# Attention layer: one pool of three PSUM banks, assigned at build time, shared by row-max matmuls and filler units

A Trainium2 kernel in raw Bass, reviewed for correctness before it was run.

## The reference

~~~python
import numpy as np
import jax
import jax.numpy as jnp
def _softmax(x, axis=-1):
    return jax.nn.softmax(x, axis=axis)
def _gelu(x):
    return jax.nn.gelu(x, approximate=True)
def _silu(x):
    return jax.nn.silu(x)
def _sigmoid(x):
    return jax.nn.sigmoid(x)
def _layernorm(x, axis=-1, eps=1e-5):
    m = jnp.mean(x, axis=axis, keepdims=True)
    v = jnp.var(x, axis=axis, keepdims=True)
    return (x - m) / jnp.sqrt(v + eps)
def _scatter_add(tgt, idx, src, axis=0):
    return tgt.at[idx].add(src)
def _segment_sum(src, seg, n):
    return jax.ops.segment_sum(src, seg, n)
kernel_name = 'mk_conv_seq_d2_conv_nchw512_101b3e'
def setup_inputs(seed: int = 0):
    np.random.seed(seed)
    _w = jnp.asarray
    def _rec_inputs():
        import jax
        import jax.numpy as jnp
        _gk = jax.random.key(seed)
        x = -0.0002928 + 1 * jax.random.normal(jax.random.fold_in(_gk, 1), (8, 512, 32, 32), jnp.float32)
        return x
    x = _rec_inputs()
    def _L0_conv_setup():
        import jax, jax.numpy as jnp
        import numpy as np
        NUM_HEADS = 8
        HEAD_DIM = 64
        GROUPS = 32
        EPS = 1e-05
        def _group_norm(x, w, b):
            B, C, H, W = x.shape
            xg = x.reshape(B, GROUPS, C // GROUPS, H, W)
            mu = xg.mean(axis=(2, 3, 4), keepdims=True)
            var = xg.var(axis=(2, 3, 4), keepdims=True)
            xn = ((xg - mu) * jax.lax.rsqrt(var + EPS)).reshape(B, C, H, W)
            return xn * w[None, :, None, None] + b[None, :, None, None]
        key = jax.random.key(seed)
        ks = jax.random.split(key, 7)
        B, C, H, W = (8, 512, 32, 32)
        x = jax.random.normal(ks[0], (B, C, H, W), dtype=jnp.float32)
        gn_w = jnp.ones((C,), dtype=jnp.float32)
        gn_b = jnp.zeros((C,), dtype=jnp.float32)
        qkv_w = jax.random.normal(ks[1], (3 * C, C), dtype=jnp.float32) * (1.0 / np.sqrt(C))
        qkv_b = jnp.zeros((3 * C,), dtype=jnp.float32)
        proj_w = jax.random.normal(ks[2], (C, C), dtype=jnp.float32) * (1.0 / np.sqrt(C))
        proj_b = jnp.zeros((C,), dtype=jnp.float32)
        return {'x': x, 'gn_w': gn_w, 'gn_b': gn_b, 'qkv_w': qkv_w, 'qkv_b': qkv_b, 'proj_w': proj_w, 'proj_b': proj_b}
    _L0_conv_all = _L0_conv_setup()
    _L0_conv_in = {k: v for k, v in _L0_conv_all.items() if k in ('gn_w', 'gn_b', 'qkv_w', 'qkv_b', 'proj_w', 'proj_b', )}
    del _L0_conv_all
    def _L1_conv_setup():
        import jax, jax.numpy as jnp
        import numpy as np
        K_TOP = 256
        LN_EPS = 1e-05
        def _layer_norm(x, w, b, eps=LN_EPS):
            m = x.mean(-1, keepdims=True)
            v = x.var(-1, keepdims=True)
            return (x - m) / jnp.sqrt(v + eps) * w + b
        key = jax.random.key(seed)
        ks = jax.random.split(key, 5)
        B, C, H, W = (16, 512, 48, 48)
        s = 1.0 / np.sqrt(C)
        x = jax.random.normal(ks[0], (B, C, H, W), jnp.float32)
        wq = jax.random.normal(ks[1], (C, C), jnp.float32) * s
        wk = jax.random.normal(ks[2], (C, C), jnp.float32) * s
        wv = jax.random.normal(ks[3], (C, C), jnp.float32) * s
        wo = jax.random.normal(ks[4], (C, C), jnp.float32) * s
        ln_w = jnp.ones((C,), jnp.float32)
        ln_b = jnp.zeros((C,), jnp.float32)
        return {'x': x, 'wq': wq, 'wk': wk, 'wv': wv, 'wo': wo, 'ln_w': ln_w, 'ln_b': ln_b}
    _L1_conv_all = _L1_conv_setup()
    _L1_conv_in = {k: v for k, v in _L1_conv_all.items() if k in ('wq', 'wk', 'wv', 'wo', 'ln_w', 'ln_b', )}
    del _L1_conv_all
    return {
        "x": x,
        "L0_conv_gn_w": _L0_conv_in["gn_w"],
        "L0_conv_gn_b": _L0_conv_in["gn_b"],
        "L0_conv_qkv_w": _L0_conv_in["qkv_w"],
        "L0_conv_qkv_b": _L0_conv_in["qkv_b"],
        "L0_conv_proj_w": _L0_conv_in["proj_w"],
        "L0_conv_proj_b": _L0_conv_in["proj_b"],
        "L1_conv_wq": _L1_conv_in["wq"],
        "L1_conv_wk": _L1_conv_in["wk"],
        "L1_conv_wv": _L1_conv_in["wv"],
        "L1_conv_wo": _L1_conv_in["wo"],
        "L1_conv_ln_w": _L1_conv_in["ln_w"],
        "L1_conv_ln_b": _L1_conv_in["ln_b"],
    }
def reference(x, L0_conv_gn_w, L0_conv_gn_b, L0_conv_qkv_w, L0_conv_qkv_b, L0_conv_proj_w, L0_conv_proj_b, L1_conv_wq, L1_conv_wk, L1_conv_wv, L1_conv_wo, L1_conv_ln_w, L1_conv_ln_b):
    import jax
    import jax.numpy as jnp
    def _L0_conv_ref(x, gn_w, gn_b, qkv_w, qkv_b, proj_w, proj_b):
        import jax, jax.numpy as jnp
        import numpy as np
        NUM_HEADS = 8
        HEAD_DIM = 64
        GROUPS = 32
        EPS = 1e-05
        def _group_norm(x, w, b):
            B, C, H, W = x.shape
            xg = x.reshape(B, GROUPS, C // GROUPS, H, W)
            mu = xg.mean(axis=(2, 3, 4), keepdims=True)
            var = xg.var(axis=(2, 3, 4), keepdims=True)
            xn = ((xg - mu) * jax.lax.rsqrt(var + EPS)).reshape(B, C, H, W)
            return xn * w[None, :, None, None] + b[None, :, None, None]
        B, C, H, W = x.shape
        N = H * W
        h = _group_norm(x, gn_w, gn_b)
        hf = h.reshape(B, C, N)
        qkv = jnp.einsum('oc,bcn->bon', qkv_w, hf) + qkv_b[None, :, None]
        qkv = qkv.reshape(B, 3, NUM_HEADS, HEAD_DIM, N)
        q, k, v = (qkv[:, 0], qkv[:, 1], qkv[:, 2])
        attn = jnp.einsum('bhdi,bhdj->bhij', q, k) * HEAD_DIM ** (-0.5)
        attn = jax.nn.softmax(attn, axis=-1)
        out = jnp.einsum('bhij,bhdj->bhdi', attn, v)
        out = out.reshape(B, C, N)
        out = jnp.einsum('oc,bcn->bon', proj_w, out) + proj_b[None, :, None]
        return x + out.reshape(B, C, H, W)
    def _L1_conv_ref(x, wq, wk, wv, wo, ln_w, ln_b):
        import jax, jax.numpy as jnp
        import numpy as np
        K_TOP = 256
        LN_EPS = 1e-05
        def _layer_norm(x, w, b, eps=LN_EPS):
            m = x.mean(-1, keepdims=True)
            v = x.var(-1, keepdims=True)
            return (x - m) / jnp.sqrt(v + eps) * w + b
        B, C, H, W = x.shape
        N = H * W
        k_actual = min(K_TOP, N)
        scale = C ** (-0.5)
        xf = x.reshape(B, C, N)
        q = jnp.einsum('oc,bcn->bon', wq, xf)
        kk = jnp.einsum('oc,bcn->bon', wk, xf)
        v = jnp.einsum('oc,bcn->bon', wv, xf)
        importance = jnp.nan_to_num(jnp.sum(xf * xf, axis=1), nan=0.0, posinf=0.0, neginf=0.0)
        _, topk_idx = jax.lax.top_k(importance, k_actual)
        idx = topk_idx[:, None, :]
        q_sel = jnp.take_along_axis(q, jnp.broadcast_to(idx, (B, C, k_actual)), axis=2).transpose(0, 2, 1)
        k_sel = jnp.take_along_axis(kk, jnp.broadcast_to(idx, (B, C, k_actual)), axis=2).transpose(0, 2, 1)
        v_sel = jnpp_take = jnp.take_along_axis(v, jnp.broadcast_to(idx, (B, C, k_actual)), axis=2).transpose(0, 2, 1)
        q_sel = _layer_norm(q_sel, ln_w, ln_b)
        k_sel = _layer_norm(k_sel, ln_w, ln_b)
        attn = jnp.einsum('bic,bjc->bij', q_sel, k_sel) * scale
        attn = jnp.nan_to_num(attn, nan=0.0, posinf=0.0, neginf=0.0)
        attn = jnp.clip(attn, -80.0, 80.0)
        attn = jax.nn.softmax(attn, axis=-1)
        attn = jnp.nan_to_num(attn, nan=0.0, posinf=0.0, neginf=0.0)
        attended = jnp.einsum('bij,bjc->bic', attn, v_sel)
        bi = jnp.arange(B)[:, None, None]
        ci = jnp.arange(C)[None, :, None]
        out = v.at[bi, ci, idx].set(attended.transpose(0, 2, 1))
        out = jnp.einsum('oc,bcn->bon', wo, out).reshape(B, C, H, W)
        return x + out
    def _gn(v, G=32, eps=1e-5):
        B_, C_, H_, W_ = v.shape
        g = v.reshape(B_, G, C_ // G, H_, W_)
        m = jnp.mean(g, axis=(2, 3, 4), keepdims=True)
        s = jnp.var(g, axis=(2, 3, 4), keepdims=True)
        return ((g - m) / jnp.sqrt(s + eps)).reshape(v.shape)
    def _ln_c(v, eps=1e-6):
        m = jnp.mean(v, axis=1, keepdims=True)
        s = jnp.var(v, axis=1, keepdims=True)
        return (v - m) / jnp.sqrt(s + eps)
    def _ln_t(v, eps=1e-5):
        m = jnp.mean(v, axis=-1, keepdims=True)
        s = jnp.var(v, axis=-1, keepdims=True)
        return (v - m) / jnp.sqrt(s + eps)
    def _to_tokens(v):
        B_, C_, H_, W_ = v.shape
        return v.reshape(B_, C_, H_ * W_).transpose(0, 2, 1)
    def _from_tokens(t, like):
        B_, C_, H_, W_ = like.shape
        return t.transpose(0, 2, 1).reshape(B_, C_, H_, W_)
    x = _L0_conv_ref(x, L0_conv_gn_w, L0_conv_gn_b, L0_conv_qkv_w, L0_conv_qkv_b, L0_conv_proj_w, L0_conv_proj_b)
    x = _L1_conv_ref(x, L1_conv_wq, L1_conv_wk, L1_conv_wv, L1_conv_wo, L1_conv_ln_w, L1_conv_ln_b)
    return x
_drawn_inputs = setup_inputs
def setup_inputs(seed=0):
    import zlib
    import numpy as np
    out = dict(_drawn_inputs(seed))
    spreads = {'L0_conv_gn_w': (1.0, 0.2),
     'L0_conv_gn_b': (0.0, 0.1),
     'L0_conv_qkv_b': (0.0, 0.1),
     'L0_conv_proj_b': (0.0, 0.1),
     'L1_conv_ln_w': (1.0, 0.6),
     'L1_conv_ln_b': (0.0, 0.8)}
    factors = {}
    for name, (base, spread) in spreads.items():
        noise = np.random.default_rng([zlib.crc32(name.encode()), seed]).standard_normal(out[name].shape)
        drawn = base * np.exp(spread * noise) if base else spread * noise
        out[name] = jnp.asarray(drawn.astype(out[name].dtype))
    for name, factor in factors.items():
        out[name] = (out[name] * factor).astype(out[name].dtype)
    return out
~~~

## The kernel before

This version passed the check below.

Parts that the change does not touch are left out, as marked.

~~~python
from contextlib import ExitStack
import numpy as np
import concourse.bass as bass
from concourse import mybir
ALU = mybir.AluOpType
ACT = mybir.ActivationFunctionType
F32 = mybir.dt.float32
F32R = mybir.dt.float32r
AX_X = mybir.AxisListType.X
P = 128
HALF = 512
BATCH, C, N = 8, 512, 1024
CT = C // P
NT = N // P
HEADS, HD = 8, 64
PAIRS = HEADS // 2
GROUP = C // 32
GN_EPS = 1e-5
ATT_SCALE = HD ** -0.5
class Count:
    def __init__(self, keys, step=1):
        self.value = {k: (n + 1) * step for n, k in enumerate(keys)}
        assert len(self.value) == len(keys)
    def __call__(self, key):
        return self.value[key]
ALL_HEADS, ALL_PAIRS = BATCH * HEADS, BATCH * PAIRS
STEPS = NT
TILES = ALL_HEADS * STEPS
PROLOGUE = [("g", 0, 0), ("g", 0, 1), ("k", 0, 0), ("k", 0, 1), ("q", 0, 0), ("q", 0, 1), ("v", 0, 0), ("v", 0, 1),
            ("vt", 0, 0), ("vt", 0, 1)]
EPILOGUE = [("o", BATCH - 1, t, i) for t in range(CT) for i in range(2)]
HALF_UNITS = (0, 1)
def begins(k0, k1, q0, q1, v0, v1, vt0, vt1, whole=()):
    begin = {("k", 0): k0, ("k", 1): k1, ("q", 0): q0, ("q", 1): q1, ("v", 0): v0, ("v", 1): v1}
    return {**{u: (s, u in whole) for u, s in begin.items()}, ("vt", 0): vt0, ("vt", 1): vt1}
PAIR_STEPS = (begins(0, 1, 6, 8, 2, 3, 3, 5, whole=(("k", 0), ("k", 1), ("v", 0), ("q", 1))),
              begins(1, 3, 5, 8, 10, 12, 12, 14),
              begins(0, 3, 6, 8, 10, 12, 12, 14),
              begins(2, 4, 6, 8, 10, 12, 12, 14))
def parts_by_step():
    at = {}
    def put(h, s, u, parts=HALF_UNITS):
        at.setdefault((h, s), []).append((u, parts))
    def spread(h, s, u):
        put(h, s, u, (0,))
        put(h + (s + 1) // STEPS, (s + 1) % STEPS, u, (1,))
    for g in range(ALL_PAIRS):
        a, b, n, b0 = 2 * g, 2 * g + 1, g + 1, g // PAIRS
# ... lines 49 to 57 left out
        for name, i in (("k", 0), ("k", 1), ("q", 0), ("q", 1), ("v", 0), ("v", 1)):
            at_step, whole = begin[name, i]
            (put if whole else spread)(a + at_step // STEPS, at_step % STEPS, (name, n, i))
        for i in range(2):
            at_step = begin["vt", i]
            put(a + at_step // STEPS, at_step % STEPS, ("vt", n, i))
        if kind == 2 and b0 + 1 < BATCH:
            put(a, 2, ("g", b0 + 1, 0))
            put(a, 5, ("g", b0 + 1, 1))
    return at
PARTS = parts_by_step()
UNITS = {at: [u for u, parts in us if 1 in parts] for at, us in PARTS.items()}
UNIT_ORDER = PROLOGUE + [u for h in range(ALL_HEADS) for s in range(STEPS) for u in UNITS.get((h, s), [])] + EPILOGUE
def piece_of(u):
    return ("o", u[1], u[2]) if u[0] == "o" else (u[0], u[1])
def piece_index(piece):
    return "vqko".index(piece[0]) * PAIRS + piece[-1] % PAIRS
PIECES = list(dict.fromkeys(piece_of(u) for u in UNIT_ORDER if u[0] in "vkqo" and u[0] != "vt"))
W_SLOTS = 2
FRESH = [m for m, piece in enumerate(PIECES) if piece_index(piece) not in map(piece_index, PIECES[:m])]
EARLY = 5
V_ORDER = [u for u in UNIT_ORDER if u[0] == "v"]
V_BEFORE = {u: w[1:] for w, u in zip(V_ORDER, V_ORDER[1:])}
def last_unit(piece):
    return (*piece, 1)
AHEAD = 3
def max_tile(h, s):
    if s < AHEAD:
        return h, NT - AHEAD + s
    return (h + 1, s - AHEAD) if h + 1 < ALL_HEADS else None
def before(h, s):
    return (h, s - 1) if s else (h - 1, STEPS - 1)
def q_slot(h):
    return h % 3
def k_slot(h):
    return h % 4
def attention_layer(nc, x, w_pieces, bias_half, bias_v, bias_o, gn_wb, x1, consts):
    ident, gmat, s_const = consts
    with ExitStack() as ctx:
        def sb(name, shape, dt=F32):
            return ctx.enter_context(nc.sbuf_tensor(name, shape, dt))
        def sem(name):
            return ctx.enter_context(nc.semaphore(name))
        wh = sb("w_high", [P, W_SLOTS, CT * P], F32R)
        wl = sb("w_low", [P, W_SLOTS, CT * P], F32R)
        xs = sb("x_tiles", [P, CT, N])
        hh = sb("h_high", [P, CT, N], F32R)
        hl = sb("h_low", [P, CT, N], F32R)
        k1 = sb("k_high_low", [P, 4, N], F32R)
        k2 = sb("k_high_one", [P, 4, N], F32R)
        q1 = sb("q_high_high", [P, 3, N], F32R)
        q2 = sb("q_low_max", [P, 3, N], F32R)
        v1 = sb("v_high", [P, 2, NT, 3, HD], F32R)
        v2 = sb("v_low", [P, 2, NT, 3, HD], F32R)
        ph = sb("p_high", [P, 2, N], F32R)
        pl = sb("p_low", [P, 2, N], F32R)
        p32 = sb("p_full", [P, 2, N])
        nd = sb("num_den", [P, 2, N])
        on = sb("o_normed", [P, N])
        oh = sb("o_high", [P, PAIRS, N], F32R)
        ol = sb("o_low", [P, PAIRS, N], F32R)
        v32 = sb("v_full", [P, HALF])
        mcol = sb("row_max", [P, 2, 2, NT])
        mtop = sb("row_max_top", [P, 2, NT], F32R)
        bh = sb("bias_qk", [HD, 3 * HEADS])
        par = sb("columns", [P, 4, CT])
        bv, bo, gn_w, gn_b = (par[:, i, :] for i in range(4))
        bst = sb("bn_parts", [P, 2, 6])
        mv = sb("mean_var", [P, CT, 2])
        carry = sb("carry", [P, 1])
        gs = sb("gn_small", [P, 9, CT])
        dcol = sb("den_columns", [P, 2, NT])
        rcol = sb("rec_columns", [P, 2, NT])
        rrow = nc.dram_tensor("rec_rows", [2, N], F32).ap()
        w_split = nc.dram_tensor("w_split", [4 * PAIRS, 2, P, CT * P], F32).ap()
        ring = ctx.enter_context(nc.psum_tensor("ring", [P, 2, N], F32))
        pmax = ctx.enter_context(nc.psum_tensor("pmax", [P, HALF], F32))
        pv = ctx.enter_context(nc.psum_tensor("pv", [P, HALF], F32))
        fill2 = ctx.enter_context(nc.psum_tensor("fill", [P, 2, HALF], F32))
        s_unit, s_sc, s_max, s_phu, s_plu = (sem(n) for n in ("s_unit", "s_sc", "s_max", "s_phu", "s_plu"))
        s_ph, s_p32, s_kqh, s_v32, s_vh, s_nd, s_oh, s_hh, s_rawh = (
            sem(n) for n in ("s_ph", "s_p32", "s_kqh", "s_v32", "s_vh", "s_nd", "s_oh", "s_hh", "s_rawh"))
        s_mtop = sem("s_mtop")
        s_mrow = [sem(f"s_mrow{i}") for i in range(2)]
        s_pl, s_mx, s_kql, s_vl, s_x1, s_rec, s_bn, s_mv, s_gst, s_gab, s_h32, s_dset, s_rawl = (
            sem(n) for n in ("s_pl", "s_mx", "s_kql", "s_vl", "s_x1", "s_rec", "s_bn", "s_mv", "s_gst", "s_gab",
                             "s_h32", "s_dset", "s_rawl"))
        s_on, s_ol, s_hl, s_rstd = (sem(n) for n in ("s_on", "s_ol", "s_hl", "s_rstd"))
        s_raw = [sem(f"s_raw{i}") for i in range(EARLY + 2)]
        s_split = [sem(f"s_split{i}") for i in range(EARLY + 2)]
        s_pset, s_f32 = sem("s_pset"), sem("s_f32")
        s_w = [sem(f"s_w{i}") for i in range(W_SLOTS)]
        s_twin = {(kind, i): sem(f"s_twin_{kind}{i}") for kind in "kq" for i in range(2)}
        s_dcol, s_rrow, s_rb = ([sem(f"{n}{a}") for a in range(2)] for n in ("s_dcol", "s_rrow", "s_rb"))
        s_xin = [sem(f"s_xin{i}") for i in range(CT)]
        s_xout = [sem(f"s_xout{i}") for i in range(CT)]
        s_par = sem("s_par")
        unit = Count(UNIT_ORDER)
        kq = Count([u for u in UNIT_ORDER if u[0] in ("k", "q")])
        vv = Count([u for u in UNIT_ORDER if u[0] == "v"])
        vt = Count([u for u in UNIT_ORDER if u[0] == "vt"])
        oo = Count([u for u in UNIT_ORDER if u[0] == "o"])
        bn2 = Count([(b, t, i) for b in range(BATCH) for t in range(CT) for i in range(2)])
        bt = Count([(b, t) for b in range(BATCH) for t in range(CT)])
        gst = Count([(b, w) for b in range(BATCH) for w in ("dev", "mean", "sq", "esum", "var", "ws", "bs")])
        in_turn = []
        for b in range(BATCH):
            in_turn += ([("r", b - 2)] if b > 1 else []) + [("x", b)]
        xin = Count(in_turn + [("r", BATCH - 2), ("r", BATCH - 1)], 16)
        xout = Count(list(range(BATCH)), 16)
        def fill_of(u):
            return fill2[:, UNIT_ORDER.index(u) % 2, :]
        h32 = Count([(0, 0)] + [(b, t) for b in range(1, BATCH) for t in range(CT)])
        def place(w):
            if w < W_SLOTS:
                return on[:, w * HALF:(w + 1) * HALF], wh[:, w, :], wl[:, w, :]
            if w < EARLY:
                a, cols = (w - W_SLOTS) // 2, slice((w % 2) * HALF, (w % 2 + 1) * HALF)
                return nd[:, a, cols], ph[:, a, cols], pl[:, a, cols]
            i = (w - EARLY) % 2
            return (xs[:, 2 * i, 0:HALF], xs[:, 2 * i, HALF:N].bitcast(F32R), xs[:, 2 * i + 1, 0:HALF].bitcast(F32R))
        def place_use(w):
            return (w, 1) if w < EARLY else (EARLY + (w - EARLY) % 2, (w - EARLY) // 2 + 1)
        block = ctx.enter_context(nc.Block())
        @block.tensor
        def _(pe):
            mm = nc.tensor.matmul
            def fill_free(u):
                n = UNIT_ORDER.index(u)
                if n < 2:
                    return
                w = UNIT_ORDER[n - 2]
                if w[0] == "g":
                    pe.wait_ge(s_gst, gst((w[1], "mean" if w[2] == 0 else "var")))
                elif w[0] == "v":
                    pe.wait_ge(s_v32, vv(w))
                elif w[0] == "vt":
                    pe.wait_ge(s_vl, vt(w))
                elif w[0] == "o":
                    pe.wait_ge(s_x1, oo(w))
                else:
                    pe.wait_ge(s_kql, kq(w))
            def project(u, parts):
                i = u[-1]
                fill = fill_of(u)
                m = PIECES.index(piece_of(u))
                slot = m % W_SLOTS
                high, low = (oh, ol) if u[0] == "o" else (hh, hl)
                if 0 in parts:
                    if m < W_SLOTS:
                        pe.wait_ge(s_rawh, m + 1)
                        pe.wait_ge(s_rawl, m + 1)
                    else:
                        pe.wait_ge(s_w[slot], 32 * (m // W_SLOTS))
                    if u[0] == "o":
                        pe.wait_ge(s_ol, PAIRS * (u[1] + 1))
                        pe.wait_ge(s_oh, PAIRS * (u[1] + 1))
                    fill_free(u)
                cols = slice(i * HALF, (i + 1) * HALF)
                for c in [2 * part + j for part in parts for j in range(2)]:
                    if u[0] == "k" and u[1] % PAIRS == 0 and i == 0:
                        pe.wait_ge(s_hl, bt((u[1] // PAIRS, c)))
                        pe.wait_ge(s_hh, bt((u[1] // PAIRS, c)))
                    w1, w2 = wh[:, slot, c * P:(c + 1) * P], wl[:, slot, c * P:(c + 1) * P]
                    mm(fill[:, :], w1, high[:, c, cols], start=(c == 0), stop=False)
                    mm(fill[:, :], w1, low[:, c, cols], start=False, stop=False)
                    last = mm(fill[:, :], w2, high[:, c, cols], start=False, stop=(c == CT - 1))
                if 1 in parts:
                    last.then_inc(s_unit, 1)
            def turn_v(u):
                fill = fill_of(u)
                fill_free(u)
                pe.wait_ge(s_v32, vv(("v", u[1], u[2])))
                for j in range(NT // 2):
                    last = nc.tensor.transpose(fill[:, j * P:(j + 1) * P], v32[:, j * P:(j + 1) * P], ident[:, :])
                last.then_inc(s_unit, 1)
            def group_sums(u):
                fill = fill_of(u)
                fill_free(u)
                if u[2] == 0:
                    pe.wait_ge(s_mv, bt((u[1], CT - 1)))
                    src = mv[:, :, 0]
                else:
                    pe.wait_ge(s_gst, gst((u[1], "esum")))
                    src = gs[:, 3, :]
                mm(fill[:, 0:CT], gmat[:, :], src, start=True, stop=True).then_inc(s_unit, 1)
            def unit_work(u, parts=HALF_UNITS):
                if u[0] == "g":
                    group_sums(u)
                elif u[0] == "vt":
                    turn_v(u)
                else:
                    project(u, parts)
            def take_first_max(i, n):
                if n == 0 and i % 4 == 0:
                    pe.wait_ge(s_kqh, kq(("q", 0, i // 4)))
                    pe.wait_ge(s_twin["q", i // 4], 32)
                    pe.wait_ge(s_kql, kq(("k", 0, 1)))
                m = i * 2 + n
                if m > 3:
                    pe.wait_ge(s_mx, m - 3)
                first = (i // 4) * HALF + i % 4
                mm(ring[:, i % 2, n * HALF:(n + 1) * HALF], q1[:, 0, first:first + HALF - 3:4],
                   k1[:, 0, n * HALF:(n + 1) * HALF], start=True, stop=True).then_inc(s_max, 1)
            def take_max(h, i, n):
                g = h // 2
                if h % 2 == 0 and i == 0:
                    pe.wait_ge(s_kql, kq(("k", g, n)))
                if h % 2 == 0 and i % 4 == 0:
                    pe.wait_ge(s_kqh, kq(("q", g, i // 4)))
                    pe.wait_ge(s_twin["q", i // 4], 32 * (g + 1))
                m = (h * NT + i) * 2 + n
                if m > 0:
                    pe.wait_ge(s_mx, m)
                first = (i // 4) * HALF + i % 4
                mm(pmax[:, :], q1[:, q_slot(h), first:first + HALF - 3:4], k1[:, k_slot(h), n * HALF:(n + 1) * HALF],
                   start=True, stop=True).then_inc(s_max, 1)
            def scores(h, s):
                t, wk, wq = h * STEPS + s, k_slot(h), q_slot(h)
                if t > 1:
                    pe.wait_ge(s_p32, t - 1)
                else:
                    pe.wait_ge(s_mx, 2 * (NT - AHEAD))
                if h % 2 == 0 and s % 4 == 0:
                    pe.wait_ge(s_kql, kq(("q", h // 2, s // 4)))
                    pe.wait_ge(s_twin["q", s // 4], 32 * (h // 2 + 1))
                if h % 2 == 0 and s == 0:
                    for i in range(2):
                        pe.wait_ge(s_twin["k", i], 32 * (h // 2 + 1))
                out = ring[:, t % 2, :]
                queries = slice((s // 4) * HALF, (s // 4 + 1) * HALF)
                keys = [slice(j * P, (j + 1) * P) for j in (2 * (s % 4), 2 * (s % 4) + 1)]
                for n in range(2):
                    mm(out[:, n * HALF:(n + 1) * HALF], k1[:, wk, keys[n]], q1[:, wq, queries], start=True, stop=False)
                if s % 4 == 0:
                    pe.wait_ge(s_mrow[s // 4], 16 * (h + 1))
                for n in range(2):
                    last = mm(out[:, n * HALF:(n + 1) * HALF], k2[0:HD + 1, wk, keys[n]], q2[0:HD + 1, wq, queries],
                              start=False, stop=True)
                last.then_inc(s_sc, 1)
            def weights_of(v, t, n):
                h, j = t // STEPS, 2 * (t % 4) + n
                return v[:, (h // 2) % 2, j, h % 2:h % 2 + 2, :].rearrange("p a d -> p (a d)")
            def weigh_high(t):
                if t % 4 == 0 and t > 0:
                    pe.wait_ge(s_nd, t // 4)
                if t % (2 * STEPS) == 0:
                    pe.wait_ge(s_vl, vt(("vt", t // (2 * STEPS), 1)))
                pe.wait_ge(s_ph, t + 1)
                for n in range(2):
                    p = ph[:, t % 2, n * HALF:(n + 1) * HALF]
                    mm(pv[:, :], weights_of(v1, t, n), p, start=(t % 4 == 0 and n == 0), stop=False)
                    last = mm(pv[:, :], weights_of(v2, t, n), p, start=False, stop=False)
                last.then_inc(s_phu, 1)
            def weigh_low(t):
                pe.wait_ge(s_pl, t + 1)
                for n in range(2):
                    last = mm(pv[:, :], weights_of(v1, t, n), pl[:, t % 2, n * HALF:(n + 1) * HALF],
                              start=False, stop=(t % 4 == 3 and n == 1))
                last.then_inc(s_plu, 1)
            def step(h, s):
                t = h * STEPS + s
                block = max_tile(h, s)
                if t > 1:
                    weigh_low(t - 2)
                scores(h, s)
                if block:
                    take_max(*block, 0)
                for u, parts in PARTS.get((h, s), []):
                    unit_work(u, parts)
                if t > 0:
                    weigh_high(t - 1)
                if block:
                    take_max(*block, 1)
            pe.wait_ge(s_const, 5)
            for u in PROLOGUE:
                unit_work(u)
                if u == ("v", 0, 0):
# ... lines 336 to 341 left out
            pe.wait_ge(s_pset, 3)
            for h in range(ALL_HEADS):
                for s in range(STEPS):
                    step(h, s)
            weigh_low(TILES - 2)
            weigh_high(TILES - 1)
            weigh_low(TILES - 1)
            for u in EPILOGUE:
                unit_work(u)
        @block.scalar
        def _(act):
            def split_high(w):
# ... lines 354 to 368 left out
            def numer_denom(t):
                h, i = t // STEPS, (t % STEPS) // 4
                act.wait_ge(s_plu, t + 1)
                if i == 0 and h > 1:
                    act.wait_ge(s_on, h - 1)
                nc.scalar.activation(nd[:, h % 2, i * HALF:(i + 1) * HALF], pv[:, :], ACT.Copy).then_inc(s_nd, 1)
            def kq_high(u):
                kind, n, i = u
                fill = fill_of(u)
                act.wait_ge(s_unit, unit(u))
                cols = slice(i * HALF, (i + 1) * HALF)
                for a in range(2):
                    h = 2 * n + a
                    if kind == "q" and h > 2:
                        act.wait_ge(s_sc, (h - 3) * STEPS + 4 * (i + 1))
                    bias = (HEADS if kind == "k" else 0) + h % HEADS
                    to = q1[0:HD, q_slot(h), cols] if kind == "q" else k1[0:HD, k_slot(h), cols]
                    last = nc.scalar.activation(to, fill[a * HD:(a + 1) * HD, :], ACT.Identity,
                                                bias=bh[:, bias:bias + 1])
                last.then_inc(s_kqh, 1)
            def v_full(u):
                p = u[1] % PAIRS
                act.wait_ge(s_unit, unit(u))
                if vv(u) > 1:
                    act.wait_ge(s_unit, unit(("vt", *V_BEFORE[u])))
                nc.scalar.activation(v32[:, :], fill_of(u)[:, :], ACT.Identity, bias=bv[:, p:p + 1]).then_inc(s_v32, 1)
            def v_high(u):
# ... lines 396 to 415 left out
            def unit_high(u):
                if u[0] in ("k", "q"):
                    kq_high(u)
                elif u[0] == "v":
                    v_full(u)
                elif u[0] == "vt":
                    v_high(u)
            def step(h, s):
                t = h * STEPS + s
                if t % 4 == 1 and t > 1:
                    numer_denom(t - 2)
                exps(t)
                for u in UNITS.get((h, s), []):
                    unit_high(u)
                b = h // HEADS + 1
# ... lines 431 to 436 left out
                if h % 2 == 0 and h > 0 and s == 7:
                    o_high(h // 2 - 1)
                if t + EARLY < len(FRESH):
                    split_high(t + EARLY)
            for w in range(EARLY):
# ... lines 442 to 444 left out
            for t in range(CT):
                normed_high(0, t)
            for u in PROLOGUE:
                unit_high(u)
            for w in range(W_SLOTS, EARLY):
                act.wait_ge(s_split[w], 32)
            for h in range(ALL_HEADS):
                for s in range(STEPS):
                    step(h, s)
            numer_denom(TILES - 1)
            o_high(ALL_PAIRS - 1)
        @block.vector
        def _(dve):
            stt, tt = nc.vector.scalar_tensor_tensor, nc.vector.tensor_tensor
            def split_low(w):
                raw, high, low = place(w)
                dve.wait_ge(s_rawh, w + 1)
                tt(low, raw, high.bitcast(F32), ALU.subtract).then_inc(s_rawl, 1)
            def reduce_first_max(i, n):
                dve.wait_ge(s_max, i * 2 + n + 1)
                nc.vector.reduce_max(mcol[:, 0, n, i:i + 1], ring[:, i % 2, n * HALF:(n + 1) * HALF], AX_X
                                     ).then_inc(s_mx, 1)
            def normed_first(t):
                nc.vector.tensor_scalar(xs[:, t, :], xs[:, t, :], gs[:, 6, t:t + 1], gs[:, 7, t:t + 1], ALU.mult,
                                        ALU.add).then_inc(s_f32, 1)
            def reduce_max(h, i, n):
                m = (h * NT + i) * 2 + n
                dve.wait_ge(s_max, m + 1)
                nc.vector.reduce_max(mcol[:, h % 2, n, i:i + 1], pmax[:, :], AX_X).then_inc(s_mx, 1)
            def top_of_halves(h, i):
                blocks = slice(4 * i, 4 * i + 4)
                dve.wait_ge(s_mx, (h * NT + 4 * i + 4) * 2)
                if h > 1:
                    dve.wait_ge(s_mrow[i], 16 * (h - 1))
                tt(mtop[:, h % 2, blocks], mcol[:, h % 2, 0, blocks], mcol[:, h % 2, 1, blocks], ALU.max
                   ).then_inc(s_mtop, 1)
            def p_low(t):
                r = t % 2
                dve.wait_ge(s_p32, t + 1)
                if t > 1:
                    dve.wait_ge(s_plu, t - 1)
                tt(pl[:, r, :], p32[:, r, :], ph[:, r, :].bitcast(F32), ALU.subtract).then_inc(s_pl, 1)
            def kq_low(u):
                kind, n, i = u
                fill = fill_of(u)
                dve.wait_ge(s_kqh, kq(u))
                cols = slice(i * HALF, (i + 1) * HALF)
                for a in range(2):
                    h = 2 * n + a
                    bias = (HEADS if kind == "k" else 0) + h % HEADS
                    w = q_slot(h) if kind == "q" else k_slot(h)
                    to = q2[0:HD] if kind == "q" else k1[HD:P]
                    high = q1[0:HD] if kind == "q" else k1[0:HD]
                    last = stt(out=to[:, w, cols], in0=fill[a * HD:(a + 1) * HD, :],
                               scalar=bh[:, bias:bias + 1], in1=high[:, w, cols].bitcast(F32),
                               op0=ALU.add, op1=ALU.subtract)
                last.then_inc(s_kql, 1)
            def v_low(u):
                n, i = u[1], u[2]
                dve.wait_ge(s_vh, vt(u))
                js = slice(4 * i, 4 * i + 4)
                tt(v2[:, n % 2, js, 0:3:2, :], fill_of(u)[:, :].rearrange("p (j a d) -> p j a d", j=4, a=2),
# ... lines 507 to 514 left out
            def group_deviation(b):
                fill = fill_of(("g", b, 0))
                dve.wait_ge(s_unit, unit(("g", b, 0)))
                tt(gs[:, 1, :], fill[:, 0:CT], mv[:, :, 0], ALU.subtract).then_inc(s_gst, 1)
                nc.vector.tensor_copy(gs[:, 8, :], fill[:, 0:CT]).then_inc(s_gst, 1)
                dve.wait_ge(s_gst, gst((b, "dev")))
                tt(gs[:, 2, :], gs[:, 1, :], gs[:, 1, :], ALU.mult).then_inc(s_gst, 1)
                dve.wait_ge(s_gst, gst((b, "sq")))
                tt(gs[:, 3, :], gs[:, 2, :], mv[:, :, 1], ALU.add).then_inc(s_gst, 1)
            def variance_out(b):
                fill = fill_of(("g", b, 1))
                dve.wait_ge(s_unit, unit(("g", b, 1)))
                nc.vector.tensor_scalar(gs[:, 4, :], fill[:, 0:CT], GN_EPS, None, ALU.add).then_inc(s_gst, 1)
            def group_scale(b):
                dve.wait_ge(s_rstd, b + 1)
# ... lines 530 to 534 left out
            def unit_low(u):
                if u[0] in ("k", "q"):
                    kq_low(u)
                elif u[0] == "vt":
                    v_low(u)
                elif u[0] == "o":
# ... lines 541 to 545 left out
            def tile_stats(b, t):
# ... lines 547 to 549 left out
                for i in range(2):
                    nc.vector.bn_stats(bst[:, i, :], xs[:, t, i * HALF:(i + 1) * HALF]).then_inc(s_bn, 1)
                dve.wait_ge(s_bn, bn2((b, t, 1)))
                nc.vector.memset(carry[:, :], 0.0)
                nc.vector.bn_aggr(mv[:, t, :], bst[:, :, :].rearrange("p a s -> p (a s)")).then_inc(s_mv, 1)
            def normed_low(b, t):
                dve.wait_ge(s_hh, bt((b, t)))
# ... lines 557 to 561 left out
            def reciprocal(h):
                a = h % 2
                dve.wait_ge(s_dcol[a], 16 * (h // 2 + 1))
                nc.vector.reciprocal(rcol[:, a, :], dcol[:, a, :]).then_inc(s_rec, 1)
            def step(h, s):
                t = h * STEPS + s
                b = h // HEADS + 1
                block = max_tile(h, s)
                if t > 0:
                    behind = before(h, s)
                    done = max_tile(*behind)
                    if done:
                        reduce_max(*done, 1)
                        if done[1] % 4 == 3:
                            top_of_halves(done[0], done[1] // 4)
                    p_low(t - 1)
                if block:
                    reduce_max(*block, 0)
                if t > 0:
                    for u in UNITS.get(behind, []):
                        unit_low(u)
                if b < BATCH:
                    if h % HEADS == 3 and s in (1, 3, 4, 5):
                        tile_stats(b, (1, 3, 4, 5).index(s))
                    if h % HEADS == 5 and s == 0:
                        group_scale(b)
# ... lines 588 to 593 left out
                if h > 0 and s == 3:
                    reciprocal(h - 1)
                if t > 0 and t - 1 + EARLY < len(FRESH):
                    split_low(t - 1 + EARLY)
            nc.vector.memset(gs[:, 0, :], -0.5).then_inc(s_dset, 1)
            for t in range(CT):
                tile_stats(0, t)
# ... lines 601 to 611 left out
            for t in range(CT):
                normed_low(0, t)
            for u in PROLOGUE[2:6]:
                unit_low(u)
            for i in range(4):
# ... lines 617 to 619 left out
            for n in range(2):
                reduce_first_max(4, n)
            for u in PROLOGUE[6:]:
                unit_low(u)
            for w in range(W_SLOTS, EARLY):
                dve.wait_ge(s_split[w], 32)
            for h in range(ALL_HEADS):
                for s in range(STEPS):
                    step(h, s)
            p_low(TILES - 1)
            reciprocal(ALL_HEADS - 1)
            o_low(ALL_PAIRS - 1)
            for u in EPILOGUE:
                unit_low(u)
        @block.gpsimd
        def _(pool):
            def normalise(h):
# ... lines 637 to 640 left out
                if a == 1:
                    pool.wait_ge(s_rstd, min((h + 3) // HEADS + 1, BATCH))
                nc.gpsimd.tensor_tensor(on[rows, :], nd[rows, a, :], on[rows, :], ALU.mult).then_inc(s_on, 1)
            def rstd(b):
# ... lines 645 to 655 left out
            rstd(0)
            for h in range(1, ALL_HEADS):
                b = h // HEADS + 1
                if h % HEADS == 5 and b < BATCH:
                    rstd(b)
                normalise(h - 1)
            normalise(ALL_HEADS - 1)
        @block.sync
        def _(sp):
            def load_raw(w):
# ... lines 666 to 677 left out
            def load_piece(m):
# ... lines 679 to 682 left out
                if m in FRESH:
                    i, use = place_use(FRESH.index(m))
                    sp.wait_ge(s_split[i], 32 * use)
                src = w_split[piece_index(PIECES[m])]
                sp.dma_start(wh[:, slot, :].bitcast(F32), src[0]).then_inc(s_w[slot], 16)
                sp.dma_start(wl[:, slot, :].bitcast(F32), src[1]).then_inc(s_w[slot], 16)
            def twins(u):
# ... lines 690 to 692 left out
                for a in range(2):
                    w = (q_slot if kind == "q" else k_slot)(2 * n + a)
                    to, high = (q1[HD:P], q1[0:HD]) if kind == "q" else (k2[0:HD], k1[0:HD])
                    sp.dma_start(to[:, w, cols].bitcast(F32), high[:, w, cols].bitcast(F32)).then_inc(s_twin[kind, i], 16)
# ... lines 697 to 719 left out
            def load_x(b, t):
                if b == 1:
                    for i in range(2):
                        sp.wait_ge(s_split[EARLY + i], 32 * ((len(FRESH) - EARLY - i + 1) // 2))
                elif b > 1:
                    sp.wait_ge(s_xout[t], xout(b - 2))
# ... lines 726 to 809 left out
TOP = 256
RT = TOP // P
LN_EPS = 1e-5
TOP_SCALE = C ** -0.5
CLIP = 80.0
FINITE = 3.4028234663852886e38
# ... lines 816 to 818 left out
ROUNDS = range(-1, BATCH + 1)
# ... lines 820 to 828 left out
HELD = dict(t=3, rows=8, q=4, k=4, s=3)
# ... lines 830 to 837 left out
def combine_weights(nc, raw4, parts):
    wq, wk, ww, wd, ident = parts
    with ExitStack() as ctx:
        def sb(name, shape, dt=F32):
            return ctx.enter_context(nc.sbuf_tensor(name, shape, dt))
        def sem(name):
            return ctx.enter_context(nc.semaphore(name))
# ... lines 845 to 848 left out
        acc = ctx.enter_context(nc.psum_tensor("w_acc", [P, CT, C], F32))
# ... lines 850 to 883 left out
        def _(pe):
            pe.wait_ge(s_low, 2)
            for c in range(CT):
                for m in range(CT):
                    for i, (a, b) in enumerate(((0, 0), (0, 1), (1, 0))):
                        last = nc.tensor.matmul(acc[:, c, :], vp[:, a, m, c * P:(c + 1) * P], op[:, b, m, :],
                                                start=(m == 0 and i == 0), stop=(m == CT - 1 and i == 2))
            last.then_inc(s_prod, 1)
def top_layer(nc, x1, y, raw4, ln_wb, shapes_only, ident):
    with ExitStack() as ctx:
        def sb(name, shape, dt=F32):
            return ctx.enter_context(nc.sbuf_tensor(name, shape, dt))
        def sem(name):
            return ctx.enter_context(nc.semaphore(name))
# ... lines 898 to 940 left out
        ring = ctx.enter_context(nc.psum_tensor("ring1", [P, SLOTS1, N], F32))
        xtok = [nc.dram_tensor(f"token_major{i}", [N, C], F32).ap() for i in range(2)]
# ... lines 943 to 953 left out
        ALL = range(BATCH)
# ... lines 955 to 967 left out
        def _(pe):
# ... lines 969 to 1079 left out
            def change(u):
                out = free(u)
                pe.wait_ge(d_lo, lo(("g", u[1])))
                pe.wait_ge(d_lo, lo(("at", u[1])))
                for r in range(RT):
                    for j in range(RT):
# ... lines 1086 to 1193 left out
        def _(dve):
# ... lines 1195 to 1251 left out
            def layer_norm(w, b):
# ... lines 1253 to 1260 left out
                v.tensor_scalar(rs[:, 0, :], mv[:, :, 1], LN_EPS, None, ALU.add).then_inc(d_ln, 1)
                dve.wait_ge(p_pow, 2 * b + "qk".index(w) + 1)
                for r in range(RT):
                    v.scalar_tensor_tensor(out=to[:, r, :], in0=src[:, r * C:(r + 1) * C], scalar=mv[:, r, 0:1],
# ... lines 1265 to 1268 left out
            def softmax_in(b):
                src = slot(("s", b)).rearrange("p (r c) -> p r c", r=RT)[:, :, 0:TOP]
                step = lambda k: dve.wait_ge(d_sm, sf((k, b)))
                dve.wait_ge(s_unit, unit(("s", b)))
                v.tensor_scalar(ex[:, :, :], src, TOP_SCALE, None, ALU.mult).then_inc(d_sm, 1)
# ... lines 1274 to 1279 left out
                step("guard")
                v.tensor_scalar(sc[:, :, :], sc[:, :, :], CLIP, -CLIP, ALU.min, ALU.max).then_inc(d_sm, 1)
                step("clip")
                v.reduce_max(sm[:, 3, :], sc[:, :, :], AX_X).then_inc(d_sm, 1)
                step("max")
                v.tensor_scalar(sm[:, 0, :], sm[:, 3, :], -1.0, None, ALU.mult).then_inc(d_sm, 1)
            def softmax_out(b):
                step = lambda k: dve.wait_ge(d_sm, sf((k, b)))
                dve.wait_ge(a_ex, RT * (b + 1))
                v.reciprocal(sm[:, 2, :], sm[:, 1, :]).then_inc(d_sm, 1)
# ... lines 1290 to 1416 left out
def make_constants(nc, ctx):
    ident = ctx.enter_context(nc.sbuf_tensor("identity", [P, P], F32))
    gmat = ctx.enter_context(nc.sbuf_tensor("group_mean", [P, P], F32))
    s_const = ctx.enter_context(nc.semaphore("s_const"))
# ... lines 1421 to 1442 left out
def kernel(**inputs):
# ... lines 1444 to 1449 left out
    arrays = dict(
# ... lines 1451 to 1460 left out
        shapes=np.concatenate([np.tile(np.arange(TOP), (P, 1)), order[None, :] < order[:, None]],
# ... lines 1462 to 1464 left out
    ap = {name: nc.dram_tensor(f"in_{name}", v.shape, F32, kind="ExternalInput").ap() for name, v in arrays.items()}
    out = nc.dram_tensor("out", [BATCH, C, N], F32, kind="ExternalOutput").ap()
    x1 = nc.dram_tensor("x1", [BATCH, C, N], F32).ap()
# ... lines 1468 to 1475 left out
~~~

## The change

The attention layer kept one PSUM bank for row-max products and two alternating banks for the projection, transpose and group-sum units. The change merges them into one tensor of three banks. A small model of the TensorE order (`bank_events`, `assign_banks`) gives each event the bank expected to be free first. Each event then waits only for the reader of that bank's previous holder, so a max product need not wait for the preceding max to be reduced.

~~~diff
--- before.py
+++ after.py
@@ -86,8 +86,45 @@
         return h, NT - AHEAD + s
     return (h + 1, s - AHEAD) if h + 1 < ALL_HEADS else None
 def before(h, s):
     return (h, s - 1) if s else (h - 1, STEPS - 1)
+BANKS = 3
+READ_BEHIND = dict(m=7, k=14, q=14, v=8, vt=12, o=8, g=8)
+def bank_events():
+    events, at, last = [], 0, {}
+    def take(e, closed=None):
+        if e not in last:
+            events.append((e, closed))
+        last[e] = at
+    for u in PROLOGUE:
+        at += 12
+        take(u)
+    for h in range(ALL_HEADS):
+        for s in range(STEPS):
+            block = max_tile(h, s)
+            at += 7
+            if block:
+                take(("m", *block, 0), before(h, s))
+            for u, parts in PARTS.get((h, s), []):
+                at += {"g": 1, "vt": 2}.get(u[0], 6 * len(parts))
+                take(u)
+            at += 5
+            if block:
+                take(("m", *block, 1))
+    for u in EPILOGUE:
+        at += 12
+        take(u)
+    return events, last
+def assign_banks():
+    events, end = bank_events()
+    until, holder, bank, had = [0] * BANKS, [None] * BANKS, {}, {}
+    for e, closed in events:
+        open_banks = [i for i in range(BANKS) if closed is None or holder[i] not in UNITS.get(closed, [])]
+        i = min(open_banks, key=lambda i: until[i])
+        bank[e], had[e] = i, holder[i]
+        until[i], holder[i] = end[e] + READ_BEHIND[e[0]], e
+    return bank, had
+BANK, HAD_BANK = assign_banks()
 def q_slot(h):
     return h % 3
 def k_slot(h):
     return h % 4
@@ -130,11 +167,10 @@
         rcol = sb("rec_columns", [P, 2, NT])
         rrow = nc.dram_tensor("rec_rows", [2, N], F32).ap()
         w_split = nc.dram_tensor("w_split", [4 * PAIRS, 2, P, CT * P], F32).ap()
         ring = ctx.enter_context(nc.psum_tensor("ring", [P, 2, N], F32))
-        pmax = ctx.enter_context(nc.psum_tensor("pmax", [P, HALF], F32))
+        banks = ctx.enter_context(nc.psum_tensor("banks", [P, BANKS, HALF], F32))
         pv = ctx.enter_context(nc.psum_tensor("pv", [P, HALF], F32))
-        fill2 = ctx.enter_context(nc.psum_tensor("fill", [P, 2, HALF], F32))
         s_unit, s_sc, s_max, s_phu, s_plu = (sem(n) for n in ("s_unit", "s_sc", "s_max", "s_phu", "s_plu"))
         s_ph, s_p32, s_kqh, s_v32, s_vh, s_nd, s_oh, s_hh, s_rawh = (
             sem(n) for n in ("s_ph", "s_p32", "s_kqh", "s_v32", "s_vh", "s_nd", "s_oh", "s_hh", "s_rawh"))
         s_mtop = sem("s_mtop")
@@ -165,9 +201,11 @@
             in_turn += ([("r", b - 2)] if b > 1 else []) + [("x", b)]
         xin = Count(in_turn + [("r", BATCH - 2), ("r", BATCH - 1)], 16)
         xout = Count(list(range(BATCH)), 16)
         def fill_of(u):
-            return fill2[:, UNIT_ORDER.index(u) % 2, :]
+            return banks[:, BANK[u], :]
+        def max_bank(h, i, n):
+            return banks[:, BANK["m", h, i, n], :]
         h32 = Count([(0, 0)] + [(b, t) for b in range(1, BATCH) for t in range(CT)])
         def place(w):
             if w < W_SLOTS:
                 return on[:, w * HALF:(w + 1) * HALF], wh[:, w, :], wl[:, w, :]
@@ -181,14 +219,17 @@
         block = ctx.enter_context(nc.Block())
         @block.tensor
         def _(pe):
             mm = nc.tensor.matmul
+            def max_count(h, i, n):
+                return (h * NT + i) * 2 + n + 1
             def fill_free(u):
-                n = UNIT_ORDER.index(u)
-                if n < 2:
+                w = HAD_BANK[u]
+                if w is None:
                     return
-                w = UNIT_ORDER[n - 2]
-                if w[0] == "g":
+                if w[0] == "m":
+                    pe.wait_ge(s_mx, max_count(*w[1:]))
+                elif w[0] == "g":
                     pe.wait_ge(s_gst, gst((w[1], "mean" if w[2] == 0 else "var")))
                 elif w[0] == "v":
                     pe.wait_ge(s_v32, vv(w))
                 elif w[0] == "vt":
@@ -265,13 +306,11 @@
                     pe.wait_ge(s_kql, kq(("k", g, n)))
                 if h % 2 == 0 and i % 4 == 0:
                     pe.wait_ge(s_kqh, kq(("q", g, i // 4)))
                     pe.wait_ge(s_twin["q", i // 4], 32 * (g + 1))
-                m = (h * NT + i) * 2 + n
-                if m > 0:
-                    pe.wait_ge(s_mx, m)
+                fill_free(("m", h, i, n))
                 first = (i // 4) * HALF + i % 4
-                mm(pmax[:, :], q1[:, q_slot(h), first:first + HALF - 3:4], k1[:, k_slot(h), n * HALF:(n + 1) * HALF],
+                mm(max_bank(h, i, n)[:, :], q1[:, q_slot(h), first:first + HALF - 3:4], k1[:, k_slot(h), n * HALF:(n + 1) * HALF],
                    start=True, stop=True).then_inc(s_max, 1)
             def scores(h, s):
                 t, wk, wq = h * STEPS + s, k_slot(h), q_slot(h)
                 if t > 1:
@@ -469,9 +508,9 @@
                                         ALU.add).then_inc(s_f32, 1)
             def reduce_max(h, i, n):
                 m = (h * NT + i) * 2 + n
                 dve.wait_ge(s_max, m + 1)
-                nc.vector.reduce_max(mcol[:, h % 2, n, i:i + 1], pmax[:, :], AX_X).then_inc(s_mx, 1)
+                nc.vector.reduce_max(mcol[:, h % 2, n, i:i + 1], max_bank(h, i, n)[:, :], AX_X).then_inc(s_mx, 1)
             def top_of_halves(h, i):
                 blocks = slice(4 * i, 4 * i + 4)
                 dve.wait_ge(s_mx, (h * NT + 4 * i + 4) * 2)
                 if h > 1:
~~~

## The check

The check is the build for the chip, then a run in the instruction-level simulator with its race detector on. The run must end, and the outputs must be finite and agree with the reference within bounds. The ways it can end:

A. it passes
B. a data race: two accesses to the same memory (SBUF, PSUM or DRAM) that nothing orders, a PSUM bank conflict among them
C. a semaphore race: a wait that different increments can meet, or an increment or clear that is not ordered with a wait and can change what the wait sees
D. deadlock or hang: instructions wait on each other for ever, whether the build finds the cycle, the simulator stops, or the run times out
E. NaN or inf turns up in an output or on the way
F. wrong values: finite, but they differ from the reference by more than the check allows
G. a read of memory that was never written or still holds another tile's data, or an access out of bounds
H. the build refuses the kernel: no space, an operand or instruction that the hardware rules do not allow, or a check of the builder such as low-precision accumulation
I. the chip stops the program with an error

## The review, before the run

**Space and names.** `ring` takes 4 banks, `banks` 3 and `pv` 1, so all 8 are used as before. Each `banks[:, i, :]` is 512 fp32, exactly one 2 KiB bank. All keys used by `BANK[...]` come from `PROLOGUE`, `PARTS`, `EPILOGUE` or the max blocks. Head 0 blocks 0 to 4 still go through `ring`.

**Who frees a bank.** `HAD_BANK` is built in the order in which PE starts events: m0, units, m1, as in `step`.
- k and q are read by ACT, then by DVE after `s_kqh`; the wait is `s_kql`.
- v is read by ACT alone (`s_v32`).
- vt is read by ACT, then DVE (`s_vl`).
- g waits for "mean" or "var", o for `s_x1`.
- A max waits for `s_mx` at `(h*NT+i)*2+n+1`. The ten first maxes make (0,5,0) number 11, which matches DVE's order.

All these counts only rise, each through the compute instructions of one engine, so no semaphore race is added.

**Deadlock: the place that deserves the least trust.** In DVE's `step`, the order is max 1 of the last step, max 0 of this step, then `unit_low` for units closed in the last step. Three choices would therefore hang:
- m0 on a bank held by a unit closed in the step before, if DVE is the unit's last reader;
- m1, or a unit, on a bank held by a unit closed in the same step, again if DVE is its last reader;
- anything on a bank whose unit has run only its first part.

The first is excluded by `holder[i] not in UNITS.get(closed, [])`. The other two rest on the `until` numbers, worked below with a = the time of m0.

- Spread unit, first part: the previous m1 frees at a, m0 at a+7, and the unit only at a+38. m1 takes a max bank.
- Second part: the unit frees at a+20, the others at a and a+7. It is never chosen.
- Following step: m0 reuses the old m0 bank, the new unit takes the old m1 bank, and m1 takes the closed unit (a+2). DVE serves that unit before m1's reduction, so this is safe.
- Step 12 (v1 first part and vt0): m0 frees at a+7. v1 takes v0's bank, where the wait is on ACT only. vt0 takes the old m1 bank (until a+20), and m1 takes m0's bank. In step 13 the half-done v1 frees at a+14 and is not picked.
- Pair kind 0, step 3 gives the same result. Whole units in steps 0, 1, 2 and 8 leave m1 a max bank, the preceding step's unit or, in the first step, a unit of the prologue.
- g units: g frees at a+9, the k closed before it at a+2. m1 takes the k, which is safe.
- The lines placing o are not shown. One o per step, whole or spread, gives a stable cycle: a new o takes the o two back or the last closed one, and the maxes use the rest.

`open_banks` never becomes empty, because no step in these patterns closes three units.

**Prologue and epilogue.** The prologue goes round the banks: k01 waits for g00, q00 for g01, q01 for k00, v00 for k01, v01 for q00, vt00 for q01, vt01 for v00. DVE runs `PROLOGUE[2:6]` before the first maxes, so none of these closes a cycle. In the epilogue each o waits for an older o or a finished event.

**Orderings that the old waits may have supplied.**
- Reuse of q slots rests on `s_sc`.
- Reuse of k slots rests on `s_unit` and PE order.
- `mtop` rests on `s_mrow`.
- `scores` and `weigh_high` wait for `s_kql`, `s_twin`, `s_mrow` and `s_vl` explicitly.
- The reuse of `p_full` follows `weigh_low`.

None of these needs the removed wait `s_mx >= m`.

**Accumulation.** The Trainium skill's page "PSUM — Partial Sum Buffer" says a `first_mm` matmul clears written-bits over its whole bank. A unit split over two steps would be corrupted by a max in its bank, but that bank is not reassigned before its second part.

**Numerics and reads.** The operands and the arithmetic are the same, and every column read has been written by its own event.

Chances: A 86%, B 3%, C 1%, D 7%, E 0.5%, F 1%, G 0.5%, H 1%, I 0%.

Forecast: A

## The result

The version passed the check.

## An earlier try

An earlier version of this change deadlocked:

~~~text
DeadlockException: Deadlock detected!
simulate(): machine quiescent with 44 timeline(s) still parked — deadlock:
  core 0 I-13872: parked on SemWait { wait: SyncWait { sync_type: semaphore, id: 101, ant_name: Some("s_unit"), wait_mode: sem_ge_imm, wait_value: Some(15), wait_reg: None }, receive_overhead_ns: 4 }
  core 0 I-17885: parked on SemWait { wait: SyncWait { sync_type: semaphore, id: 103, ant_name: Some("s_max"), wait_mode: sem_ge_imm, wait_value: Some(19), wait_reg: None }, receive_overhead_ns: 7 }
  core 0 I-17887: parked on DeviceAcquire { device: Engine { engine: DVE, component: WAIT_STAGE }, role: OTHER, parts: DeviceParts { mask: 65535, mode: 0 } }
  core 0 I-17889: parked on DeviceAcquire { device: Engine { engine: DVE, component: WAIT_STAGE }, role: OTHER, parts: DeviceParts { mask: 65535, mode: 0 } }
  core 0 I-17891: parked on DeviceAcquire { device: Engine { engine: DVE, component: WAIT_STAGE }, role: OTHER, parts: DeviceParts { mask: 65535, mode: 0 } }
  core 0 I-17893: parked on DeviceAcquire { device: Engine { engine: DVE, component: WAIT_STAGE }, role: OTHER, parts: DeviceParts { mask: 65535, mode: 0 } }
[cut]
~~~

From that version to this one:

~~~diff
--- before.py
+++ after.py
@@ -84,54 +84,51 @@
 def max_tile(h, s):
     if s < AHEAD:
         return h, NT - AHEAD + s
     return (h + 1, s - AHEAD) if h + 1 < ALL_HEADS else None
 def before(h, s):
     return (h, s - 1) if s else (h - 1, STEPS - 1)
 BANKS = 3
 READ_BEHIND = dict(m=7, k=14, q=14, v=8, vt=12, o=8, g=8)
 def bank_events():
-    events, at, end = [], 0, {}
+    events, at, last = [], 0, {}
+    def take(e, closed=None):
+        if e not in last:
+            events.append((e, closed))
+        last[e] = at
     for u in PROLOGUE:
-        events.append(u)
         at += 12
-        end[u] = at
+        take(u)
     for h in range(ALL_HEADS):
         for s in range(STEPS):
             block = max_tile(h, s)
-            at += 6
+            at += 7
             if block:
-                events.append(("m", *block, 0))
-                at += 1
-                end[events[-1]] = at
+                take(("m", *block, 0), before(h, s))
             for u, parts in PARTS.get((h, s), []):
-                if 0 in parts:
-                    events.append(u)
                 at += {"g": 1, "vt": 2}.get(u[0], 6 * len(parts))
-                end[u] = at
-            at += 4
+                take(u)
+            at += 5
             if block:
-                events.append(("m", *block, 1))
-                at += 1
-                end[events[-1]] = at
+                take(("m", *block, 1))
     for u in EPILOGUE:
-        events.append(u)
         at += 12
-        end[u] = at
-    return events, end
+        take(u)
+    return events, last
 def assign_banks():
     events, end = bank_events()
-    until, holder, bank, last = [0] * BANKS, [None] * BANKS, {}, {}
-    for e in events:
-        i = min(range(BANKS), key=lambda i: until[i])
-        bank[e], last[e] = i, holder[i]
+    until, holder, bank, had = [0] * BANKS, [None] * BANKS, {}, {}
+    for e, closed in events:
+        open_banks = [i for i in range(BANKS) if closed is None or holder[i] not in UNITS.get(closed, [])]
+        i = min(open_banks, key=lambda i: until[i])
+        bank[e], had[e] = i, holder[i]
         until[i], holder[i] = end[e] + READ_BEHIND[e[0]], e
-    return bank, last
+    return bank, had
 BANK, HAD_BANK = assign_banks()
 def q_slot(h):
     return h % 3
 def k_slot(h):
     return h % 4
 def attention_layer(nc, x, w_pieces, bias_half, bias_v, bias_o, gn_wb, x1, consts):
     ident, gmat, s_const = consts
     with ExitStack() as ctx:
         def sb(name, shape, dt=F32):
~~~

## Which parts matter

Each of these was run through the same check:

- the change without its part at lines 185 to 190 (from `def fill_free(u):`) of the kernel before: was refused by the build ("ValueError: ('m', 0, 5, 0) is not in list /   line 381, in _: step(h, s) /   line 361, in step: take_max(*block, 0)")

## Why

**The riskiest place is the first max product of a step.** On DVE, `step` runs `reduce_max(*done, 1)`, `p_low(t - 1)` and `reduce_max(*block, 0)`, and only then `unit_low` for the units closed one step earlier. On PE, `take_max(*block, 0)` calls `fill_free(("m", h, i, n))` before its matmul. If that bank's previous holder is a unit whose last reader is DVE's `unit_low` for the step before, PE waits for `unit_low`. DVE reaches that only after the reduction that needs PE's product.

**The earlier try fell exactly there.** The ten first maxes make (0,5,0) number 11, so (1,1,0) is number 19, and `max_tile(0, 4)` returns (1, 1). The log shows a wait on `s_max` for 19, which is DVE's `reduce_max(1, 1, 0)` in step (0,4).

The printed model gives the bank, provided the left-out lines 49 to 57 add no unit to the first steps and use the first row of `PAIR_STEPS` for the first pair:
- Before m0 of step (0,3), bank 0 holds (m,0,7,1) until 199, bank 1 (m,0,7,0) until 182, and bank 2 (v,1,0) until 195.
- m0 is placed at 199 in bank 1, until 206.
- (v,1,1) takes bank 2, until 225 + 8 = 233.
- (vt,1,0) takes bank 0, until 207 + 12 = 219.
- m1 takes bank 1, until 212 + 7 = 219.

For m0 of step (0,4), banks 0 and 1 tie at 219, and `min` returns the first. That is the bank of (vt,1,0), which closed in step (0,3). PE waits for `s_vl`, which DVE raises after the reduction it is parked on.

The other printed wait, `s_unit` for 15, fits. Under the same assumption unit 15 is (v,1,1), whose second part comes after that max in PE's step. PE's own parked line is not among the printed ones; the log is cut.

**What repairs it.** In that region the step sums did not change: 6 + 1 became 7 and 4 + 1 became 5. The effective difference is `holder[i] not in UNITS.get(closed, [])`. `UNITS` for (0,3) contains (vt,1,0), so bank 0 is barred and bank 1 is chosen. PE then waits for `s_mx` at 18, the reduction DVE does first in step (0,4).

**Reuse of a bank.** `HAD_BANK` names the previous holder, and `fill_free` waits for its last reader: `s_kql` for k and q, `s_v32` for v, `s_vl` for vt, `s_gst` for g, `s_x1` for o, and `max_count` on `s_mx` for maxes. `max_count` equals DVE's running number, because `reduce_max` is issued in that order.

**Half-done units.** No rule bars a bank whose unit has run only its first part; only `until` does, through the final end time in `last`. Above it is 233 against 206 for m1, and 233 against 219 for the next m0. Had an event taken that bank, `fill_free` would wait for the reader of an unfinished unit, and PE would block itself.

**The part left out.** The old `fill_free` looks events up in `UNIT_ORDER`, and the build stopped with "('m', 0, 5, 0) is not in list". This shows that the rewrite belongs with the new call in `take_max`. It says nothing about run-time order.

**Not settled.** Only m0 is protected by a rule. The choices for m1 and for units rest on the step times in `bank_events` and the numbers in `READ_BEHIND`; other numbers or other step tables were not run. Whether the change saves time is not shown.

## On a chip

Bank choice is fixed at build and reuse is ordered by semaphores, so other instruction times on a chip should not reopen the cycle; this rests on the code. The Trainium skill's page "PSUM — Partial Sum Buffer" says that two engines on one bank and quadrant at once raise an error, and the waits in `fill_free` and on `s_unit`, `s_max`, `s_kqh` and `s_vh` are what keep them apart in `banks`. No chip run is shown.

## The review in hindsight

The forecast of A was right. The deciding step was setting DVE's order beside PE's, naming "m0 on a bank held by a unit closed in the step before" as a hang, and closing it with the line `holder[i] not in UNITS.get(closed, [])`. The earlier try died in that very case.

Two small points remain. At "vt0 takes the old m1 bank (until a+20), and m1 takes m0's bank" the review did not compute m1's figure, which is a + 13 + 7, also a+20. The two banks tie there, so without the filter the lower bank index would decide the next m0; the review discussed only the half-done v1 at that point.

The accumulation paragraph says a split unit "would be corrupted by a max in its bank". `fill_free` would first wait for a reader that cannot yet run, so the outcome would be a hang, as the review's own deadlock list says.

## What to carry to other kernels

When a build-time table assigns shared buffers, write each engine's in-step order side by side and check every reuse: the consumer's release of the old holder must come before its wait for the new product. An estimate of which buffer frees first is not a guarantee; in the earlier try a tie at one number was enough to hang. Make the program-order rule an explicit filter, and look for ties and thin margins wherever only estimates decide.
